# A change to a kernel

A Trainium2 kernel in Tile for eight cores. Each change is traced through the code before it is run; then its result is given, and at the end why.

## The inputs

From the reference program:

~~~python
kernel_name = 'mk_xattn_ffn_d1_seqx_r4_0c28ee'
~~~

The reference program's inputs, by name, type and shape, before any split over the cores:

~~~text
x: bfloat16 [8, 256, 256]
ctx_1024: bfloat16 [8, 256, 256]
L0_xattn_Wq: bfloat16 [256, 256]
L0_xattn_bq: bfloat16 [256]
L0_xattn_Wk: bfloat16 [256, 256]
L0_xattn_bk: bfloat16 [256]
L0_xattn_Wv: bfloat16 [256, 256]
L0_xattn_bv: bfloat16 [256]
L0_xattn_Wo: bfloat16 [256, 256]
L0_xattn_bo: bfloat16 [256]
L0_ffn_Wr: bfloat16 [8, 256]
L0_ffn_W1: bfloat16 [8, 1024, 256]
L0_ffn_b1: bfloat16 [8, 1024]
L0_ffn_W2: bfloat16 [8, 256, 1024]
L0_ffn_b2: bfloat16 [8, 256]
~~~

## The kernel

This version passes the check below.

~~~python
from concourse import mybir
from concourse.masks import make_identity
BF = mybir.dt.bfloat16
F32 = mybir.dt.float32
I32 = mybir.dt.int32
U32 = mybir.dt.uint32
A = mybir.AluOpType
AF = mybir.ActivationFunctionType
AX = mybir.AxisListType
E = mybir.EngineType
SAFE2 = 16.0 * 60.0 * 60.0
ALL = ("core_a", "core_b", "hbm")
def input_shard_spec():
    return {"x": (ALL, None, None), "ctx_1024": (ALL, None, None)}
def kernel(tc, ins, outs):
    nc = tc.nc
    out = outs[0]
    x = ins["x"][0]
    ctx = ins["ctx_1024"][0]
    Wq, Wk, Wv, Wo = (ins[f"L0_xattn_W{c}"][:, :] for c in "qkvo")
    bq, bv, bo = (ins[f"L0_xattn_b{c}"] for c in "qvo")
    Wr = ins["L0_ffn_Wr"][:, :]
    W1, b1 = ins["L0_ffn_W1"], ins["L0_ffn_b1"]
    W2, b2 = ins["L0_ffn_W2"], ins["L0_ffn_b2"]
    V, S, G, T = nc.vector, nc.scalar, nc.gpsimd, nc.tensor
    with (
        tc.sbuf_pool(name="const", bufs=1) as cp,
        tc.sbuf_pool(name="work", bufs=2) as wp,
        tc.psum_pool(name="ps", bufs=1) as pp,
        tc.manual_schedule(engines={E.PE, E.Activation, E.DVE, E.Pool}),
    ):
        BUFS = {"t": 3, "m": 1, "o": 1, "h": 2, "y": 1}
        def ps(tag, shape, dt, name):
            return pp.tile(shape, dt, name=name, tag=tag, bufs=BUFS[tag])
        ctxT = cp.tile([128, 2, 256], BF, name="ctxT")
        WvT = cp.tile([128, 2, 256], BF, name="WvT")
        WoT = cp.tile([128, 2, 256], BF, name="WoT")
        W1T = [cp.tile([128, 2, 1024], BF, name=f"W1T{e}") for e in range(8)]
        W2T = [cp.tile([128, 8, 256], BF, name=f"W2T{e}") for e in range(8)]
        xin = [cp.tile([128, 256], BF, name=f"xin{t}") for t in range(2)]
        Wqn = cp.tile([128, 2, 256], BF, name="Wqn")
        Wkn = cp.tile([128, 2, 256], BF, name="Wkn")
        Wrn = cp.tile([8, 256], BF, name="Wrn")
        b1n = cp.tile([64, 128], BF, name="b1n")
        b2n = cp.tile([8, 256], BF, name="b2n")
        bvo = cp.tile([1, 2, 256], BF, name="bvo")
        bpad = cp.tile([1, 16, 32], BF, name="bpad")
        ident = cp.tile([128, 128], BF, name="ident")
        r2 = "(t p) c -> p t c"
        S.dma_start(xin[0][:], x[0:128, :])
        S.dma_start(Wkn[:], Wk.rearrange(r2, p=128))
        S.dma_start(Wqn[:], Wq.rearrange(r2, p=128))
        nc.sync.dma_start_transpose(ctxT[:], ctx)
        nc.sync.dma_start_transpose(WvT[:], Wv)
        nc.sync.dma_start_transpose(WoT[:], Wo)
        for e in range(8):
            nc.sync.dma_start_transpose(W1T[e][:], W1[e])
            nc.sync.dma_start_transpose(W2T[e][:], W2[e])
        wz = cp.tile([128, 256], BF, name="wz")
        V.memset(wz[:], 0.0)
        make_identity(nc, ident[:])
        V.memset(bpad[:, :, 16:32], 0.0)
        G.dma_start(bpad[:, :, 0:16], bq[:].rearrange("(o h d) -> o h d", o=1, d=16))
        iota_i = cp.tile([128, 8], I32, name="iota_i")
        G.iota(iota_i[:], pattern=[[1, 8]], base=0, channel_multiplier=0)
        G.dma_start(xin[1][:], x[128:256, :])
        G.dma_start(bvo[:, 0, :], bv[:].unsqueeze(0))
        G.dma_start(bvo[:, 1, :], bo[:].unsqueeze(0))
        G.dma_start(Wrn[:], Wr)
        G.dma_start(b1n[:], b1[:, :].rearrange("e (t m) -> (e t) m", m=128))
        mhalf = cp.tile([128, 1], F32, name="mhalf")
        V.memset(mhalf[:], -0.5)
        ones = cp.tile([1, 256], BF, name="ones")
        V.memset(ones[:], 1.0)
        WkP = cp.tile([128, 2, 16, 32], BF, name="WkP")
        V.memset(WkP[:, :, :, 16:32], 0.0)
        WqP = cp.tile([128, 2, 16, 32], BF, name="WqP")
        V.memset(WqP[:, :, :, 16:32], 0.0)
        Vaug = cp.tile([128, 2, 16, 17], BF, name="Vaug")
        V.memset(Vaug[:, :, :, 16:17], 1.0)
        colones = cp.tile([128, 1], BF, name="colones")
        V.memset(colones[:], 1.0)
        blk = cp.tile([128, 4], BF, name="blk")
        V.memset(blk[:], 0.0)
        for j in range(4):
            V.memset(blk[32 * j : 32 * j + 32, j : j + 1], 1.0)
        identF = cp.tile([128, 128], F32, name="identF")
        V.tensor_copy(identF[:], ident[:])
        iota8 = cp.tile([128, 8], F32, name="iota8")
        V.tensor_copy(iota8[:], iota_i[:])
        dz = wp.tile([128, 1], F32, name="dz")
        S.copy(dz[:], mhalf[:])
        wu = ps("h", [128, 256], F32, "wu")
        def warm_pe(n):
            for _ in range(n):
                T.matmul(wu[:], wz[:, 0:128], wz[:], start=True, stop=True)
        warm_pe(14)
        def pad_tr(nat, nm):
            p = ps("t", [128, 2, 2, 128], BF, "p" + nm)
            for c in range(2):
                for o in range(2):
                    T.transpose(p[:, c, o, :], nat[:, o, c * 128 : c * 128 + 128], ident[:])
            return p
        def pad_copy(p, dst, c, eng):
            v = p[:, c].rearrange("p o (h d) -> p (o h) d", d=16)
            (eng.copy if eng is S else eng.tensor_copy)(dst[:, c, :, 0:16], v)
        def wslice(w, c, g):
            return w[:, c, 4 * g : 4 * g + 4, :].rearrange("p a b -> p (a b)")
        def q_mm(o, t, g, last=True):
            T.matmul(o, bpad[:, 4 * g : 4 * g + 4, :].rearrange("o a b -> o (a b)"), ones[:, 0:128], start=True, stop=False)
            for c in range(2):
                T.matmul(o, wslice(WqP, c, g), xnT[t][:, c, :], start=False, stop=(last and c == 1))
        def ln_stats(src, nm):
            st = wp.tile([128, 6], F32, name="st" + nm)
            mv = wp.tile([128, 2], F32, name="mv" + nm)
            ve = wp.tile([128, 1], F32, name="ve" + nm)
            rs = wp.tile([128, 1], F32, name="rs" + nm)
            V.bn_stats(st[:], src[:])
            V.bn_aggr(mv[:], st[:])
            V.tensor_scalar(ve[:], mv[:, 1:2], 1e-5, None, op0=A.add)
            G.tensor_tensor(rs[:], ve[:], mhalf[:], op=A.pow)
            return mv, rs
        def ln_apply(dst, src, mv, rs):
            V.tensor_scalar(dst[:], src[:], mv[:, 0:1], rs[:, 0:1], op0=A.subtract, op1=A.mult)
        KT = cp.tile([128, 4, 256], BF, name="KT")
        xnT = [cp.tile([128, 2, 128], BF, name=f"xnT{t}") for t in range(2)]
        QT = [cp.tile([128, 4, 128], BF, name=f"QT{t}") for t in range(2)]
        xn = [cp.tile([128, 256], BF, name=f"xn{t}") for t in range(2)]
        KS = cp.tile([128, 4, 256], BF, name="KS")
        QS = [cp.tile([128, 4, 128], BF, name=f"QS{t}") for t in range(2)]
        def k_mm(gp):
            kp = ps("ht"[gp], [128, 2, 256], F32, "kp")
            for i in range(2):
                for c in range(2):
                    T.matmul(kp[:, i, :], wslice(WkP, c, 2 * gp + i), ctxT[:, c, :], start=(c == 0), stop=(c == 1))
            return kp
        def x_tr(t):
            xp = ps("t", [128, 2, 128], BF, "xp")
            for c in range(2):
                T.transpose(xp[:, c, :], xn[t][:, c * 128 : c * 128 + 128], ident[:])
            return xp
        a0 = ln_stats(xin[0], "a0")
        pk = pad_tr(Wkn, "wk")
        pad_copy(pk, WkP, 0, V)
        pad_copy(pk, WkP, 1, S)
        ln_apply(xn[0], xin[0], *a0)
        a1 = ln_stats(xin[1], "a1")
        k0 = k_mm(0)
        S.copy(KT[:, 0:2, :], k0[:])
        pq = pad_tr(Wqn, "wq")
        xp0 = x_tr(0)
        pad_copy(pq, WqP, 0, V)
        V.tensor_copy(xnT[0][:], xp0[:])
        pad_copy(pq, WqP, 1, V)
        k1 = k_mm(1)
        S.copy(KT[:, 2:4, :], k1[:])
        G.tensor_tensor(KS[:], KT[:], KT[:], op=A.mult)
        def q_all(t):
            for gp, tag in enumerate("ym"):
                qp = ps(tag, [128, 2, 128], F32, f"qp{gp}")
                for i in range(2):
                    q_mm(qp[:, i, :], t, 2 * gp + i)
                V.tensor_copy(QT[t][:, 2 * gp : 2 * gp + 2, :], qp[:])
        q_all(0)
        PT = [cp.tile([128, 16, 2, 128], BF, name=f"PT{t}") for t in range(2)]
        Ops = [None, None]
        def st_mm(dst, n, q):
            g0, j = 2 * (n // 4), n % 4
            r = slice(32 * j, 32 * j + 32)
            for i in range(2):
                for k in range(2):
                    T.matmul(dst[:, i, k, :], KT[r, g0 + i, k * 128 : k * 128 + 128], q[r, i, :], start=True, stop=True)
        def st(t, n):
            g0 = 2 * (n // 4)
            tp = ps("t", [128, 2, 2, 128], F32, "tp")
            st_mm(tp, n, QT[t][:, g0 : g0 + 2, :])
            return tp
        def ex(t, n, tp):
            h0 = 8 * (n // 4) + n % 4
            return S.activation(PT[t][:, h0 : h0 + 5 : 4, :, :], tp[:], AF.Exp, scale=0.25)
        def pv(t, n):
            h0 = 8 * (n // 4) + n % 4
            for h in (h0, h0 + 4):
                for k in range(2):
                    T.matmul(Ops[t][:, h, 0:17], PT[t][:, h, k, :], Vaug[:, k, h, :], start=(k == 0), stop=(k == 1))
        def true_max_attention(t):
            negI = wp.tile([128, 128], BF, name="negI")
            V.tensor_scalar(negI[:], ident[:], -1.0, None, op0=A.mult)
            onerow = wp.tile([128, 128], BF, name="onerow")
            V.memset(onerow[:], 1.0)
            stg = wp.tile([128, 4, 128], BF, name="stg")
            V.memset(stg[:], 0.0)
            for gp in range(2):
                g0 = 2 * gp
                for j in range(4):
                    sp = ps("m", [128, 2, 256], F32, "sp")
                    r = slice(32 * j, 32 * j + 32)
                    for i in range(2):
                        T.matmul(sp[:, i, :], QT[t][r, g0 + i, :], KT[r, g0 + i, :], start=True, stop=True)
                    V.tensor_reduce(stg[:, g0 : g0 + 2, 32 * j], sp[:], axis=AX.X, op=A.max)
                mT = ps("y", [128, 2, 128], F32, "mT")
                for i in range(2):
                    T.matmul(mT[:, i, :], stg[:, g0 + i, :], negI[:], start=True, stop=True)
                ms = wp.tile([128, 2, 128], BF, name="ms")
                V.tensor_copy(ms[:], mT[:])
                for j in range(4):
                    tp = ps("y", [128, 2, 2, 128], F32, "tpm")
                    r = slice(32 * j, 32 * j + 32)
                    for i in range(2):
                        for k in range(2):
                            T.matmul(tp[:, i, k, :], KT[r, g0 + i, k * 128 : k * 128 + 128], QT[t][r, g0 + i, :], start=True, stop=False)
                            T.matmul(tp[:, i, k, :], onerow[r, :], ms[r, i, :], start=False, stop=True)
                    ex(t, 4 * gp + j, tp)
                    pv(t, 4 * gp + j)
        tps = {}
        def se(t, n):
            tps[t, n] = st(t, n)
            ex(t, n, tps[t, n])
        se(0, 0)
        for k in range(2):
            vp = ps("hy"[k], [128, 256], F32, "vp")
            for c in range(2):
                T.matmul(vp[:], ctxT[:, c, k * 128 : k * 128 + 128], WvT[:, c, :], start=(c == 0), stop=(c == 1))
            V.tensor_copy(Vaug[:, k, :, 0:16], vp[:].rearrange("p (h d) -> p h d", d=16))
        se(0, 1)
        ln_apply(xn[1], xin[1], *a1)
        se(0, 2)
        Ops[0] = ps("o", [128, 16, 32], F32, "Ops0")
        V.tensor_tensor(QS[0][:], QT[0][:], QT[0][:], op=A.mult)
        xp1 = ps("m", [128, 2, 128], BF, "xp1")
        for c in range(2):
            T.transpose(xp1[:, c, :], xn[1][:, c * 128 : c * 128 + 128], ident[:])
        V.tensor_copy(xnT[1][:], xp1[:])
        se(0, 3)
        pv(0, 0)
        q_all(1)
        V.tensor_tensor(QS[1][:], QT[1][:], QT[1][:], op=A.mult)
        se(0, 4)
        pv(0, 1)
        warm_pe(2)
        nrm = ps("m", [128, 4, 4, 4], F32, "nrm")
        for g in range(4):
            for k in range(2):
                T.matmul(nrm[:, k, g, :], KS[:, g, k * 128 : k * 128 + 128], blk[:], start=True, stop=True)
        for t in range(2):
            for g in range(4):
                T.matmul(nrm[:, 2 + t, g, :], QS[t][:, g, :], blk[:], start=True, stop=True)
        nm = wp.tile([128, 2], BF, name="nm")
        V.tensor_reduce(nm[:], nrm[:].rearrange("p (a b) g j -> p a (b g j)", a=2), axis=AX.X, op=A.max)
        se(0, 5)
        pv(0, 2)
        warm_pe(2)
        nt = ps("m", [1, 2, 128], F32, "nt")
        for i in range(2):
            T.matmul(nt[:, i, :], nm[:, i : i + 1], ident[:], start=True, stop=True)
        n2 = wp.tile([1, 2], F32, name="n2")
        V.tensor_reduce(n2[:], nt[:], axis=AX.X, op=A.max)
        bnd = wp.tile([1, 1], F32, name="bnd")
        V.tensor_tensor(bnd[:], n2[:, 0:1], n2[:, 1:2], op=A.mult)
        flag = wp.tile([1, 1], I32, name="flag")
        V.tensor_scalar(flag[:], bnd[:], SAFE2, None, op0=A.is_gt)
        se(0, 6)
        pv(0, 3)
        warm_pe(2)
        boX = cp.tile([1, 256], BF, name="boX")
        WrT = cp.tile([128, 2, 8], F32, name="WrT")
        b1T = cp.tile([128, 64], F32, name="b1T")
        cps = ps("h", [128, 2], F32, "cps")
        for c in range(2):
            T.matmul(cps[:, c : c + 1], bvo[:, 0, c * 128 : c * 128 + 128], ones[:, 0:1], start=True, stop=True)
        colb = wp.tile([128, 2], BF, name="colb")
        V.tensor_copy(colb[:], cps[:])
        wrp = ps("h", [128, 2, 8], BF, "wrp")
        for c in range(2):
            T.transpose(wrp[:, c, :], Wrn[:, c * 128 : c * 128 + 128], ident[0:8, 0:8])
        V.tensor_copy(WrT[:], wrp[:])
        se(0, 7)
        pv(0, 4)
        b1p = ps("m", [128, 64], BF, "b1p")
        T.transpose(b1p[:], b1n[:], ident[0:64, 0:64])
        V.tensor_copy(b1T[:], b1p[:])
        G.dma_start(b2n[:], b2[:, :])
        warm_pe(2)
        tps[1, 0] = st(1, 0)
        pv(0, 5)
        bop = ps("h", [1, 256], F32, "bop")
        T.matmul(bop[:], colb[:, 0:1], WoT[:, 0, :], start=True, stop=False)
        T.matmul(bop[:], colb[:, 1:2], WoT[:, 1, :], start=False, stop=False)
        T.matmul(bop[:], ones[:, 0:1], bvo[:, 1, :], start=False, stop=True)
        V.tensor_copy(boX[:], bop[:])
        tps[1, 1] = st(1, 1)
        pv(0, 6)
        pv(0, 7)
        unsafe = nc.values_load(flag[0:1, 0:1], min_val=0, max_val=1, engines=[E.PE, E.DVE, E.Activation])
        with tc.If(unsafe != 0):
            true_max_attention(0)
        x1 = [cp.tile([128, 256], F32, name=f"x1{t}") for t in range(2)]
        x2 = [cp.tile([128, 256], F32, name=f"x2{t}") for t in range(2)]
        x2T = [cp.tile([128, 2, 128], BF, name=f"x2T{t}") for t in range(2)]
        x2F = [cp.tile([128, 2, 128], F32, name=f"x2F{t}") for t in range(2)]
        wgt = [cp.tile([128, 8], F32, name=f"wgt{t}") for t in range(2)]
        acc = [cp.tile([128, 256], F32, name=f"acc{t}") for t in range(2)]
        OT = [cp.tile([128, 2, 128], BF, name=f"OT{t}") for t in range(2)]
        On = [cp.tile([128, 256], BF, name=f"On{t}") for t in range(2)]
        def tail_norm(t):
            rec = wp.tile([128, 16], F32, name="rec")
            V.reciprocal(rec[:], Ops[t][:, :, 16])
            V.tensor_tensor(
                On[t][:].rearrange("p (h d) -> p h d", d=16),
                Ops[t][:, :, 0:16],
                rec[:].unsqueeze(2).to_broadcast([128, 16, 16]),
                op=A.mult,
            )
        def tail_tr(t):
            op_ = ps("m", [128, 2, 128], BF, "op_")
            for c in range(2):
                T.transpose(op_[:, c, :], On[t][:, c * 128 : c * 128 + 128], ident[:])
            V.tensor_copy(OT[t][:], op_[:])
        def tail_wo(t):
            xo = ps("m", [128, 256], F32, "xo")
            T.matmul(xo[:], ones[:, 0:128], boX[:], start=True, stop=False)
            for c in range(2):
                T.matmul(xo[:], OT[t][:, c, :], WoT[:, c, :], start=False, stop=(c == 1))
            V.tensor_tensor(x1[t][:], xo[:], xin[t][:], op=A.add)
            return ln_stats(x1[t], f"b{t}")
        def tail_x2(t):
            xp = ps("m", [128, 2, 128], F32, "xp2")
            for c in range(2):
                T.transpose(xp[:, c, :], x2[t][:, c * 128 : c * 128 + 128], identF[:])
            V.tensor_copy(x2T[t][:], xp[:])
            V.tensor_copy(x2F[t][:], xp[:])
        def route_a(t):
            lg = ps("m", [128, 8], F32, "lg")
            for c in range(2):
                T.matmul(lg[:], x2F[t][:, c, :], WrT[:, c, :], start=(c == 0), stop=(c == 1))
            sc = wp.tile([128, 8], F32, name="sc")
            m8 = wp.tile([128, 8], F32, name="m8")
            i8 = wp.tile([128, 8], U32, name="i8")
            V.tensor_copy(sc[:], lg[:])
            V.max(m8[:], sc[:])
            V.max_index(i8[:], m8[:], sc[:])
            d = wp.tile([128, 1], F32, name="d")
            V.tensor_tensor(d[:], m8[:, 1:2], m8[:, 0:1], op=A.subtract)
            fi = wp.tile([128, 2], F32, name="fi")
            V.tensor_copy(fi[:], i8[:, 0:2])
            return d, fi
        def route_b(t, d, fi):
            th = wp.tile([128, 1], F32, name="th")
            S.activation(th[:], d[:], AF.Tanh, scale=0.5)
            w12 = wp.tile([128, 2], F32, name="w12")
            V.tensor_scalar(w12[:, 0:1], th[:], -0.5, 0.5, op0=A.mult, op1=A.add)
            V.tensor_scalar(w12[:, 1:2], th[:], 0.5, 0.5, op0=A.mult, op1=A.add)
            oh = wp.tile([128, 2, 8], F32, name="oh")
            for k in range(2):
                V.tensor_scalar(oh[:, k, :], iota8[:], fi[:, k : k + 1], w12[:, k : k + 1], op0=A.is_equal, op1=A.mult)
            V.tensor_tensor(wgt[t][:], oh[:, 0, :], oh[:, 1, :], op=A.add)
            wgb = wp.tile([128, 8], BF, name=f"wgb{t}")
            V.tensor_copy(wgb[:], wgt[t][:])
            return wgb
        def route_c(t, wgb):
            wTp = ps("m", [8, 128], BF, "wTp")
            T.transpose(wTp[:], wgb[:], ident[:])
            wT = wp.tile([8, 128], BF, name="wT")
            V.tensor_copy(wT[:], wTp[:])
            return wT
        def route_d(t, wT):
            b2p = ps("m", [128, 256], F32, "b2p")
            T.matmul(b2p[:], wT[:], b2n[:], start=True, stop=True)
            V.tensor_tensor(acc[t][:], b2p[:], x1[t][:], op=A.add)
        def s1(n):
            tps[1, n] = st(1, n)
        def e1(n):
            ex(1, n, tps[1, n])
        e1(0)
        e1(1)
        tail_norm(0)
        s1(2)
        e1(2)
        s1(3)
        e1(3)
        warm_pe(4)
        tail_tr(0)
        Ops[1] = ps("o", [128, 16, 32], F32, "Ops1")
        pv(1, 0)
        s1(4)
        e1(4)
        warm_pe(2)
        bq0 = tail_wo(0)
        pv(1, 1)
        s1(5)
        e1(5)
        pv(1, 2)
        warm_pe(2)
        s1(6)
        e1(6)
        pv(1, 3)
        warm_pe(3)
        s1(7)
        e1(7)
        ln_apply(x2[0], x1[0], *bq0)
        for n in range(4, 8):
            pv(1, n)
            warm_pe(2)
        with tc.If(unsafe != 0):
            true_max_attention(1)
        fin = [cp.tile([128, 256], BF, name=f"fin{t}") for t in range(2)]
        warm = wp.tile([128, 1], F32, name="warm")
        S.activation(warm[:], mhalf[:], AF.Gelu)
        def w1_half(t, e, hT, half):
            ph = ps("ht"[half], [128, 4, 128], F32, "ph")
            for i in range(4):
                m = 4 * half + i
                for c in range(2):
                    T.matmul(ph[:, i, :], W1T[e][:, c, m * 128 : m * 128 + 128], x2T[t][:, c, :], start=(c == 0), stop=(c == 1))
            if half == 0:
                for i in range(4):
                    S.activation(hT[:, i, :], ph[:, i, :], AF.Gelu, bias=b1T[:, e * 8 + i : e * 8 + i + 1])
            else:
                hb = wp.tile([128, 4, 128], F32, name="hb")
                V.tensor_tensor(hb[:], ph[:], b1T[:, e * 8 + 4 : e * 8 + 8].unsqueeze(2).to_broadcast([128, 4, 128]), op=A.add)
                S.activation(hT[:, 4:8, :], hb[:], AF.Gelu)
        def w2_mm(t, e, hT):
            py = ps("y", [128, 256], F32, "py")
            for m in range(8):
                T.matmul(py[:], hT[:, m, :], W2T[e][:, m, :], start=(m == 0), stop=(m == 7))
            return py
        def w2_acc(t, e, py, last):
            dst = fin if last else acc
            V.scalar_tensor_tensor(dst[t][:], py[:], wgt[t][:, e : e + 1], acc[t][:], op0=A.mult, op1=A.add)
        box = {}
        warm_pe(2)
        tail_x2(0)
        warm_pe(3)
        def f0():
            box["r0"] = route_a(0)
        def f1():
            box["wgb0"] = route_b(0, *box["r0"])
        def f2():
            tail_tr(1)
        def f3():
            box["wT0"] = route_c(0, box["wgb0"])
        def f4():
            box["b1"] = tail_wo(1)
        def f5():
            route_d(0, box["wT0"])
        def f6():
            ln_apply(x2[1], x1[1], *box["b1"])
        def f7():
            tail_x2(1)
        def f8():
            box["r1"] = route_a(1)
        def f9():
            box["wgb1"] = route_b(1, *box["r1"])
        def f10():
            box["wT1"] = route_c(1, box["wgb1"])
        def f11():
            route_d(1, box["wT1"])
        side = {
            (0, 0): [f0, lambda: tail_norm(1)],
            (0, 1): [f1, f2],
            (0, 2): [],
            (1, 0): [f3, f4],
            (1, 1): [f5],
            (1, 2): [],
            (2, 0): [f6],
            (2, 1): [f7],
            (3, 0): [f8],
            (3, 1): [f9],
            (4, 0): [f10],
            (4, 1): [f11],
        }
        order = [(0, 0), (0, 1), (0, 2), (0, 3), (1, 0), (1, 1), (1, 2), (1, 3), (0, 4), (0, 5), (1, 4), (0, 6), (0, 7), (1, 5), (1, 6), (1, 7)]
        hTs = []
        def run_w2(u):
            t, e = order[u]
            w2_acc(t, e, w2_mm(t, e, hTs[u]), e == 7)
        for u, (t, e) in enumerate(order):
            hTs.append(wp.tile([128, 8, 128], BF, name="hT", bufs=4))
            for half in range(2):
                w1_half(t, e, hTs[u], half)
                for f in side.get((u, half), ()):
                    f()
            if 1 <= u < 14:
                run_w2(u - 1)
        run_w2(13)
        run_w2(14)
        run_w2(15)
        every = [cp.tile([128, 8, 256], BF, name=f"every{t}") for t in range(2)]
        ov = out[:, :, :].rearrange("r (t p) h -> t p r h", p=128)
        for t in range(2):
            G.tensor_copy(every[t][:, 0, 0:8], fin[0][:, 0:8])
        with tc.collective(replica_groups=[list(range(8))], shared_outs=[every[0][:], every[1][:]], sems=2) as cc:
            for t in range(2):
                cc.remote_dma_broadcast_einops(every[t][:], fin[t][:], remote_sem=cc.sems[t], repeat="R p f -> S p R f")
                cc.wait_inc(cc.sems[t], 16, acquire=[every[t][:]])
                nc.sync.dma_start(ov[t], every[t][:])
~~~

## The check

Each version is built for the chip and then run in the instruction-level simulator with its race detector on. The run must end, and the outputs must be finite and agree with the reference within bounds. A version can fail by a data race, a semaphore race, a deadlock, NaN or inf, wrong values, a read of memory that it has not written, or a refusal by the build. The simulator fills memory that was never written with NaN and refuses most reads of bytes that still belong to an earlier tile. Tile gives a tile its slot at its first write; tiles of one tag take their slots in the order in which the code first writes them, while other ready work may be reordered; a deadlock over slots is found when the kernel is built.

## Change 1, to the kernel above

~~~diff
--- before.py
+++ after.py
@@ -45,6 +45,7 @@
         b2n = cp.tile([8, 256], BF, name="b2n")
         bvo = cp.tile([1, 2, 256], BF, name="bvo")
         bpad = cp.tile([1, 16, 32], BF, name="bpad")
+        bcol = cp.tile([128, 4], F32, name="bcol")
         ident = cp.tile([128, 128], BF, name="ident")
         r2 = "(t p) c -> p t c"
         S.dma_start(xin[0][:], x[0:128, :])
@@ -95,21 +96,22 @@
             for _ in range(n):
                 T.matmul(wu[:], wz[:, 0:128], wz[:], start=True, stop=True)
         warm_pe(14)
-        def pad_tr(nat, nm):
-            p = ps("t", [128, 2, 2, 128], BF, "p" + nm)
-            for c in range(2):
-                for o in range(2):
-                    T.transpose(p[:, c, o, :], nat[:, o, c * 128 : c * 128 + 128], ident[:])
+        bps = ps("m", [128, 4], F32, "bps")
+        for g in range(4):
+            T.matmul(bps[:, g : g + 1], bpad[:, 4 * g : 4 * g + 4, :].rearrange("o a b -> o (a b)"), ones[:, 0:1], start=True, stop=True)
+        def pad_tr(nat, c, tag):
+            p = ps(tag, [128, 2, 128], BF, "pw")
+            for o in range(2):
+                T.transpose(p[:, o, :], nat[:, o, c * 128 : c * 128 + 128], ident[:])
             return p
         def pad_copy(p, dst, c, eng):
-            v = p[:, c].rearrange("p o (h d) -> p (o h) d", d=16)
+            v = p[:].rearrange("p o (h d) -> p (o h) d", d=16)
             (eng.copy if eng is S else eng.tensor_copy)(dst[:, c, :, 0:16], v)
         def wslice(w, c, g):
             return w[:, c, 4 * g : 4 * g + 4, :].rearrange("p a b -> p (a b)")
-        def q_mm(o, t, g, last=True):
-            T.matmul(o, bpad[:, 4 * g : 4 * g + 4, :].rearrange("o a b -> o (a b)"), ones[:, 0:128], start=True, stop=False)
-            for c in range(2):
-                T.matmul(o, wslice(WqP, c, g), xnT[t][:, c, :], start=False, stop=(last and c == 1))
+        def q_mm(o, t, g):
+            for c in range(2):
+                T.matmul(o, wslice(WqP, c, g), xnT[t][:, c, :], start=(c == 0), stop=(c == 1))
         def ln_stats(src, nm):
             st = wp.tile([128, 6], F32, name="st" + nm)
             mv = wp.tile([128, 2], F32, name="mv" + nm)
@@ -140,18 +142,19 @@
                 T.transpose(xp[:, c, :], xn[t][:, c * 128 : c * 128 + 128], ident[:])
             return xp
         a0 = ln_stats(xin[0], "a0")
-        pk = pad_tr(Wkn, "wk")
-        pad_copy(pk, WkP, 0, V)
-        pad_copy(pk, WkP, 1, S)
+        pk = [pad_tr(Wkn, c, "t") for c in range(2)]
+        pad_copy(pk[0], WkP, 0, V)
+        pad_copy(pk[1], WkP, 1, S)
+        V.tensor_copy(bcol[:], bps[:])
         ln_apply(xn[0], xin[0], *a0)
         a1 = ln_stats(xin[1], "a1")
         k0 = k_mm(0)
         S.copy(KT[:, 0:2, :], k0[:])
-        pq = pad_tr(Wqn, "wq")
+        pq = [pad_tr(Wqn, c, "ty"[c]) for c in range(2)]
         xp0 = x_tr(0)
-        pad_copy(pq, WqP, 0, V)
+        pad_copy(pq[0], WqP, 0, V)
         V.tensor_copy(xnT[0][:], xp0[:])
-        pad_copy(pq, WqP, 1, V)
+        pad_copy(pq[1], WqP, 1, V)
         k1 = k_mm(1)
         S.copy(KT[:, 2:4, :], k1[:])
         G.tensor_tensor(KS[:], KT[:], KT[:], op=A.mult)
@@ -160,7 +163,9 @@
                 qp = ps(tag, [128, 2, 128], F32, f"qp{gp}")
                 for i in range(2):
                     q_mm(qp[:, i, :], t, 2 * gp + i)
-                V.tensor_copy(QT[t][:, 2 * gp : 2 * gp + 2, :], qp[:])
+                V.tensor_tensor(
+                    QT[t][:, 2 * gp : 2 * gp + 2, :], qp[:], bcol[:, 2 * gp : 2 * gp + 2].unsqueeze(2).to_broadcast([128, 2, 128]), op=A.add
+                )
         q_all(0)
         PT = [cp.tile([128, 16, 2, 128], BF, name=f"PT{t}") for t in range(2)]
         Ops = [None, None]
@@ -216,28 +221,36 @@
         def se(t, n):
             tps[t, n] = st(t, n)
             ex(t, n, tps[t, n])
-        se(0, 0)
+        def sts(t, *ns):
+            for n in ns:
+                tps[t, n] = st(t, n)
+        def exs(t, *ns):
+            for n in ns:
+                ex(t, n, tps[t, n])
+        sts(0, 0, 1)
+        exs(0, 0, 1)
         for k in range(2):
             vp = ps("hy"[k], [128, 256], F32, "vp")
             for c in range(2):
                 T.matmul(vp[:], ctxT[:, c, k * 128 : k * 128 + 128], WvT[:, c, :], start=(c == 0), stop=(c == 1))
             V.tensor_copy(Vaug[:, k, :, 0:16], vp[:].rearrange("p (h d) -> p h d", d=16))
-        se(0, 1)
         ln_apply(xn[1], xin[1], *a1)
-        se(0, 2)
+        sts(0, 2, 3)
+        exs(0, 2, 3)
         Ops[0] = ps("o", [128, 16, 32], F32, "Ops0")
-        V.tensor_tensor(QS[0][:], QT[0][:], QT[0][:], op=A.mult)
         xp1 = ps("m", [128, 2, 128], BF, "xp1")
         for c in range(2):
             T.transpose(xp1[:, c, :], xn[1][:, c * 128 : c * 128 + 128], ident[:])
         V.tensor_copy(xnT[1][:], xp1[:])
-        se(0, 3)
         pv(0, 0)
+        warm_pe(2)
         q_all(1)
+        V.tensor_tensor(QS[0][:], QT[0][:], QT[0][:], op=A.mult)
         V.tensor_tensor(QS[1][:], QT[1][:], QT[1][:], op=A.mult)
-        se(0, 4)
+        sts(0, 4, 5)
+        exs(0, 4, 5)
         pv(0, 1)
-        warm_pe(2)
+        pv(0, 2)
         nrm = ps("m", [128, 4, 4, 4], F32, "nrm")
         for g in range(4):
             for k in range(2):
@@ -247,9 +260,8 @@
                 T.matmul(nrm[:, 2 + t, g, :], QS[t][:, g, :], blk[:], start=True, stop=True)
         nm = wp.tile([128, 2], BF, name="nm")
         V.tensor_reduce(nm[:], nrm[:].rearrange("p (a b) g j -> p a (b g j)", a=2), axis=AX.X, op=A.max)
-        se(0, 5)
-        pv(0, 2)
-        warm_pe(2)
+        sts(0, 6, 7)
+        exs(0, 6, 7)
         nt = ps("m", [1, 2, 128], F32, "nt")
         for i in range(2):
             T.matmul(nt[:, i, :], nm[:, i : i + 1], ident[:], start=True, stop=True)
@@ -259,10 +271,11 @@
         V.tensor_tensor(bnd[:], n2[:, 0:1], n2[:, 1:2], op=A.mult)
         flag = wp.tile([1, 1], I32, name="flag")
         V.tensor_scalar(flag[:], bnd[:], SAFE2, None, op0=A.is_gt)
-        se(0, 6)
         pv(0, 3)
+        pv(0, 4)
         warm_pe(2)
         boX = cp.tile([1, 256], BF, name="boX")
+        xb = [cp.tile([128, 256], F32, name=f"xb{t}") for t in range(2)]
         WrT = cp.tile([128, 2, 8], F32, name="WrT")
         b1T = cp.tile([128, 64], F32, name="b1T")
         cps = ps("h", [128, 2], F32, "cps")
@@ -270,26 +283,27 @@
             T.matmul(cps[:, c : c + 1], bvo[:, 0, c * 128 : c * 128 + 128], ones[:, 0:1], start=True, stop=True)
         colb = wp.tile([128, 2], BF, name="colb")
         V.tensor_copy(colb[:], cps[:])
-        wrp = ps("h", [128, 2, 8], BF, "wrp")
+        wrp = ps("y", [128, 2, 8], BF, "wrp")
         for c in range(2):
             T.transpose(wrp[:, c, :], Wrn[:, c * 128 : c * 128 + 128], ident[0:8, 0:8])
         V.tensor_copy(WrT[:], wrp[:])
-        se(0, 7)
-        pv(0, 4)
-        b1p = ps("m", [128, 64], BF, "b1p")
-        T.transpose(b1p[:], b1n[:], ident[0:64, 0:64])
-        V.tensor_copy(b1T[:], b1p[:])
-        G.dma_start(b2n[:], b2[:, :])
-        warm_pe(2)
-        tps[1, 0] = st(1, 0)
-        pv(0, 5)
+        sts(1, 0)
         bop = ps("h", [1, 256], F32, "bop")
         T.matmul(bop[:], colb[:, 0:1], WoT[:, 0, :], start=True, stop=False)
         T.matmul(bop[:], colb[:, 1:2], WoT[:, 1, :], start=False, stop=False)
         T.matmul(bop[:], ones[:, 0:1], bvo[:, 1, :], start=False, stop=True)
         V.tensor_copy(boX[:], bop[:])
-        tps[1, 1] = st(1, 1)
+        pv(0, 5)
+        b1p = ps("m", [128, 64], BF, "b1p")
+        T.transpose(b1p[:], b1n[:], ident[0:64, 0:64])
+        V.tensor_copy(b1T[:], b1p[:])
+        G.dma_start(b2n[:], b2[:, :])
+        sts(1, 1)
         pv(0, 6)
+        bob = ps("y", [128, 256], F32, "bob")
+        T.matmul(bob[:], ones[:, 0:128], boX[:], start=True, stop=True)
+        for t in range(2):
+            V.tensor_tensor(xb[t][:], bob[:], xin[t][:], op=A.add)
         pv(0, 7)
         unsafe = nc.values_load(flag[0:1, 0:1], min_val=0, max_val=1, engines=[E.PE, E.DVE, E.Activation])
         with tc.If(unsafe != 0):
@@ -318,10 +332,9 @@
             V.tensor_copy(OT[t][:], op_[:])
         def tail_wo(t):
             xo = ps("m", [128, 256], F32, "xo")
-            T.matmul(xo[:], ones[:, 0:128], boX[:], start=True, stop=False)
-            for c in range(2):
-                T.matmul(xo[:], OT[t][:, c, :], WoT[:, c, :], start=False, stop=(c == 1))
-            V.tensor_tensor(x1[t][:], xo[:], xin[t][:], op=A.add)
+            for c in range(2):
+                T.matmul(xo[:], OT[t][:, c, :], WoT[:, c, :], start=(c == 0), stop=(c == 1))
+            V.tensor_tensor(x1[t][:], xo[:], xb[t][:], op=A.add)
             return ln_stats(x1[t], f"b{t}")
         def tail_x2(t):
             xp = ps("m", [128, 2, 128], F32, "xp2")
@@ -371,36 +384,32 @@
             tps[1, n] = st(1, n)
         def e1(n):
             ex(1, n, tps[1, n])
-        e1(0)
-        e1(1)
+        exs(1, 0, 1)
         tail_norm(0)
-        s1(2)
-        e1(2)
-        s1(3)
-        e1(3)
-        warm_pe(4)
+        sts(1, 2, 3)
+        exs(1, 2, 3)
+        warm_pe(2)
         tail_tr(0)
+        sts(1, 4)
+        exs(1, 4)
+        bq0 = tail_wo(0)
         Ops[1] = ps("o", [128, 16, 32], F32, "Ops1")
         pv(1, 0)
-        s1(4)
-        e1(4)
-        warm_pe(2)
-        bq0 = tail_wo(0)
         pv(1, 1)
-        s1(5)
-        e1(5)
+        sts(1, 5, 6)
+        exs(1, 5, 6)
         pv(1, 2)
-        warm_pe(2)
-        s1(6)
-        e1(6)
         pv(1, 3)
-        warm_pe(3)
-        s1(7)
-        e1(7)
+        warm_pe(2)
+        sts(1, 7)
+        exs(1, 7)
+        pv(1, 4)
+        warm_pe(2)
+        pv(1, 5)
+        warm_pe(2)
+        pv(1, 6)
         ln_apply(x2[0], x1[0], *bq0)
-        for n in range(4, 8):
-            pv(1, n)
-            warm_pe(2)
+        pv(1, 7)
         with tc.If(unsafe != 0):
             true_max_attention(1)
         fin = [cp.tile([128, 256], BF, name=f"fin{t}") for t in range(2)]
~~~

### Trace

1. Hunks in order.
- New `bcol` [128,4] F32 in `cp`.
- New PSUM tile `bps` (tag m, four one-column matmuls). `pad_tr` now makes one [128,2,128] tile per `c` with a tag argument; `q_mm` drops its bias matmul.
- `pk` is two t tiles; `pq` is one t tile and one y tile; `V.tensor_copy(bcol[:], bps[:])` is added.
- `q_all` evacuates with an add of `bcol`.
- `sts`/`exs` batch the scores; `QS[0]` moves after `q_all(1)`; pv and warm calls are re-spaced.
- New `xb`; `wrp` moves from h to y; `b1p` and the b2n DMA move; new `bob` on y.
- `tail_wo` drops the boX matmul and adds `xb`.
- The t=1 score section is reordered.

2. Bias column. `bpad[:, 4*g:4*g+4, :]` is a [1,128] stationary and `ones[:, 0:1]` a [1,1] moving operand, so the result is [128,1]: partition 32a+b holds the padded bias of head 4g+a. `wslice(WqP, c, g)` has the same 4x32 column order, so partition p of group g wants `bcol[p, g]`. In `q_all`, gp=0 uses columns 0:2 and gp=1 uses 2:4, against i=0,1 giving g=2gp+i. These match. The bytes of `bpad` come from `V.memset(bpad[:, :, 16:32], 0.0)` and the G DMA into 0:16, both above the matmul, and `V.memset(ones[:], 1.0)` is also above it.

3. Do the four `start=True` matmuls in one bank damage each other? Per the Trainium skill's PSUM page, the first-matmul flag clears status bits, not data, over the bank. Each column is a single-matmul group with nothing accumulated later, so all four survive. All four have K=1 at row 0, so a single row tile writes that bank.

4. `q_mm` now runs c=0 with start and c=1 without. The groups i=0 and i=1 are sequential, so c=1 of i=0 lands before the clear of i=1. Values: previously bias plus products in fp32, now the fp32 add on DVE; the bias is bf16-exact in `bcol`. Both forms round once to BF in `QT`.

5. Operand legality of the add: `qp` is in PSUM and `bcol` broadcast in SBUF, so only one tensor input comes from PSUM. Shapes are [128,2,128] against [128,2,1] broadcast; the output is SBUF BF. Legal.

6. `pad_tr`: `nat[:, o, c*128:c*128+128]` goes to `p[:, o, :]`, and `p[:]` rearranged as (o h) d gives 16 heads x 16, fitting `dst[:, c, :, 0:16]`. c=0 and c=1 fill both planes of WkP and WqP. The strides (128 for o, 16 for h with 8 entries) merge. `pk[0]` is read by V and `pk[1]` by S from different banks.

7. Tag t, three slots, with the manual engines in code order. Writes run pk0, pk1, pq0, xp0, k1, tp00, tp01, tp02, tp03. xp0 is the fourth and needs pk0 free: `pad_copy(pk[0], WkP, 0, V)` stands earlier and needs only PE work already issued. k1 needs pk1, read by S ahead of the `KT` copy. tp00 needs pq0 (V pad_copy), tp01 needs xp0 (V copy to xnT), tp02 needs k1 (S copy), and tp03 needs tp00 (`exs(0, 0, 1)`, earlier on S). No PE write waits for a later reader.

8. Middle and last trips of t. `sts(0, 4, 5)` needs tp01 and tp02, read by exs already issued. `sts(0, 6, 7)` needs tp03, tp04. Then tp10 and tp11 stay unread across the If; they need tp05 and tp06. After it `exs(1, 0, 1)` precedes `sts(1, 2, 3)`, where tp12 takes tp07's slot and tp13 takes tp10's. `sts(1, 4)` needs tp11; `sts(1, 5, 6)` needs tp12, tp13; tp17 needs tp14. At most two are unread at once, against three slots.

9. Tag y, one slot: pq1, qp0(t=0), vp (k=1), qp0(t=1), wrp, bob. Could qp0 wait on a reader behind it? `pad_copy(pq[1], WqP, 1, V)` is before `q_all(0)`. vp waits for the qp0 add; qp0(1) for the Vaug copy; wrp for the second qp0 add; bob for `V.tensor_copy(WrT[:], wrp[:])`. The bob readers precede the If whose `mT` is next. Each reader is earlier code.

10. Tag m: bps, qp1, xp1, qp1, nrm, nt, b1p, then op_, xo. bps is read by V before `q_all(0)`, and no m write lies between. b1p follows the `n2` reduce. op_ follows b1T; xo follows the OT copy.

11. Tag h, two slots: `wu` keeps one until its final `warm_pe(3)` after `tail_x2(0)`, so the others share one: k0 (S copy), vp, cps, bop. bop needs cps read by `V.tensor_copy(colb[:], cps[:])`, which is earlier. Moving wrp off h only shortens this chain. The first `ph` follows boX's copy.

12. Cross-engine cycle near bob: PE issues bop, pv(0,5), transpose b1p, st(1,1), pv(0,6), bob. bob waits for boX, a V copy waiting on bop. V then does b1T and the `xb` adds. All arrows point back in code order. `WoT` arrives by a sync DMA independent of these engines.

13. `xb` contents: `ones[:, 0:128]` times `boX` gives boX on all 128 rows; adding `xin[t]` gives residual plus bias. `x1 = xo + xb` equals the former sum. xb is written before its read in `tail_wo`, outside any If. One PSUM input again. `tail_wo` starts at c=0, stops at c=1.

14. Coverage: pv(0, 0..7) and pv(1, 0..7) each occur once, after their ex: pv(0,2) after `exs(0, 2, 3)`, pv(0,4) after `exs(0, 4, 5)`, pv(1,4) after `exs(1, 4)`, pv(1,7) after `exs(1, 7)`. `true_max_attention(1)` still follows all of them. pv(1,0) takes the single o slot after `tail_norm(0)` read Ops[0].

15. Row tiles: the skill's PSUM page warns that different row tiles must not write one bank together. In `sts(0, 0, 1)` j=0 and j=1 write different t tiles, hence different banks. Within one `tp`, j is fixed.

16. `QS[0]` after `q_all(1)` still precedes `nrm`, and `QT[0]` is not rewritten. `bq0` is set before `ln_apply(x2[0], ...)`. No caller passes `last` to `q_mm`. SBUF grows by about 2 KiB per partition, with roughly 150 KiB used; small.

17. Weighing: no cycle, unwritten read, illegal operand or changed value was found. The riskiest new access is `bob` in the single y slot, reading boX in the middle of the PE stream; `V.tensor_copy(WrT[:], wrp[:])` and `V.tensor_copy(boX[:], bop[:])`, both earlier, close it. The forecast is a pass.

Verdict before the run: it passes the check (chance of passing: 90 in 100).

### Result

The version passed the check.

## Why change 1 passed

A near version deadlocked:

~~~text
concourse.bass_interp.DeadlockException: Deadlock detected!
Tile mT_502 (needed by I-479, BassTileConditionalBlock from kernel.py::308) is waiting for a slot of tag 'y' of pool 'ps' (bufs=1); all of that tag's slots are held by bob_460.
If the tiles on a line above must be live at the same time, raise bufs= for their tag or give some of them another tag.
Core 0, ins I-656, InstActivation from kernel.py::185 deadlocked waiting for instruction I-479, BassTileConditionalBlock from kernel.py::308 to start in instruction I-656
Core 0, ins I-657, InstActivation from kernel.py::185 deadlocked waiting for instruction I-656, InstActivation from kernel.py::185 to start in instruction I-657
[cut]
~~~

From that version to this one:

~~~diff
--- before.py
+++ after.py
@@ -303,5 +303,6 @@
         bob = ps("y", [128, 256], F32, "bob")
         T.matmul(bob[:], ones[:, 0:128], boX[:], start=True, stop=True)
-        V.tensor_tensor(xb[0][:], bob[:], xin[0][:], op=A.add)
+        for t in range(2):
+            V.tensor_tensor(xb[t][:], bob[:], xin[t][:], op=A.add)
         pv(0, 7)
         unsafe = nc.values_load(flag[0:1, 0:1], min_val=0, max_val=1, engines=[E.PE, E.DVE, E.Activation])
@@ -386,5 +387,4 @@
         exs(1, 0, 1)
         tail_norm(0)
-        V.tensor_tensor(xb[1][:], bob[:], xin[1][:], op=A.add)
         sts(1, 2, 3)
         exs(1, 2, 3)
~~~

The place most likely to break is `bob`, the last tile to take the only slot of tag y before the conditional block. Inside that block `true_max_attention(0)` writes `mT`, also of tag y, so the block cannot start until every reader of `bob` has run.

In this version both readers stand in the loop `for t in range(2):` directly above `pv(0, 7)`, before `with tc.If(unsafe != 0):`. They wait only for `bob` and for `xin`, so the slot is free when the block needs it.

The near version kept the reader for `xb[0]` there and put `V.tensor_tensor(xb[1][:], bob[:], xin[1][:], op=A.add)` after `tail_norm(0)`, behind the block on the Vector engine. The block waited for that add to release y, and the add stood behind the block. The diff shows the place of the add, and the message shows the wait: `mT_502`, needed by I-479, waits for tag 'y', whose slots "are held by bob_460", and I-656 waits for I-479 to start.

The rule comes from the code (`"y": 1` and `tc.manual_schedule`) and the message: where the reader's engine is one that the conditional block uses too and is kept in code order by `tc.manual_schedule`, a tile holding the only slot of a tag, which the block needs for another tile, must have its last reader before the block. Tile found this while building, so the near version gave no program.

On a chip. No chip run of this version is shown, and a pass in the simulator leaves that open.

The trace in hindsight. The forecast was right. Step 9 decided it, with "The bob readers precede the If whose `mT` is next"; step 17 names `bob` as the riskiest access but closes it with the lines before it rather than with its own readers.

Step 10 is false in "b1p, then op_, xo": the next m tile after `b1p` is `sp`, which the block makes 8 times (2 by 4), each tile written by two matmuls. `V.tensor_copy(b1T[:], b1p[:])` stands before the block and frees m for it.

The pass settles the doubts over t, h and the batched scores in the checker. Whether the fallback arm ran with these inputs is not shown by the result, so its arithmetic is left open.

To carry over. When a change adds a PSUM tile on a one-slot tag ahead of a conditional block whose body writes another tile of that tag, and `tc.manual_schedule` keeps the readers' engine, one that the block uses too, in code order, check that every reader of the tile, not only the first, stands before the block.
